# A change to a kernel

A Trainium2 kernel in raw Bass. Each change is traced through the code before it is run; then its result is given, and at the end why.

## The inputs

From the reference program:

~~~python
kernel_name = 'mk_decoder_preln_d1_seqx_r8_e352e4'
~~~

The reference program's inputs, by name, type and shape:

~~~text
x: float32 [64, 64, 128]
ctx_1024: float32 [64, 64, 128]
L0_attn_Wq: float32 [128, 128]
L0_attn_bq: float32 [128]
L0_attn_Wk: float32 [128, 128]
L0_attn_bk: float32 [128]
L0_attn_Wv: float32 [128, 128]
L0_attn_bv: float32 [128]
L0_attn_Wo: float32 [128, 128]
L0_attn_bo: float32 [128]
L0_attn_rel_key: float32 [256, 8]
L0_xattn_Wq: float32 [128, 128]
L0_xattn_bq: float32 [128]
L0_xattn_Wk: float32 [128, 128]
L0_xattn_bk: float32 [128]
L0_xattn_Wv: float32 [128, 128]
L0_xattn_bv: float32 [128]
L0_xattn_Wo: float32 [128, 128]
L0_xattn_bo: float32 [128]
L0_ffn_Wg: float32 [8, 128]
L0_ffn_bg: float32 [8]
L0_ffn_W1: float32 [8, 64, 128]
L0_ffn_W2: float32 [8, 128, 64]
~~~

## The kernel

This version passes the check below. Parts that the changes do not touch are left out, as marked.

~~~python
import concourse.bass as bass
import concourse.mybir as mybir
from concourse.alu_op_type import AluOpType as ALU
F32 = mybir.dt.float32
BF16 = mybir.dt.bfloat16
U32 = mybir.dt.uint32
ACT = mybir.ActivationFunctionType
AX = mybir.AxisListType
B, S, D = 64, 64, 128
H, HD = 16, 8
HP = H // 2
NPAIR = B // 2
CP = 4
NCH = NPAIR // CP
CT = CP * 128
HALF = CT // 2
SC = H * S
E, R = 8, 64
NC4 = E * R // 128
TOPK = 2
LORA = 2.0
EPS = 1e-5
NEG = -1.0e30
NSPLIT = 3
NPROD = 6
RUNS = ((0, 3, 0), (3, 2, 1), (5, 1, 2))
KROWS = 64 + NPROD * HD
VW = 18
def build(nc, x_in, ctx_in, w, out):
    from contextlib import ExitStack
    ctx = ExitStack()
    with ctx:
        def sb(name, shape, dt=F32):
            return ctx.enter_context(nc.sbuf_tensor(name, shape, dt))
        def sem(name):
            return ctx.enter_context(nc.semaphore(name))
        X = sb("X", [128, NPAIR, D])
        ident = sb("ident", [128, 128])
        identb = sb("identb", [128, 128], BF16)
        maskneg = sb("maskneg", [128, S], BF16)
        ones = sb("ones", [1, 128])
        wall = sb("wall", [128, 2, 4, D])
        wt = {(n, a): wall[:, a - 1, k, :] for a in (1, 2) for k, n in enumerate("qkvo")}
# ... lines 44 to 60 left out
        V = sb("V", [128, NPAIR * 2, HP, VW])
# ... lines 62 to 67 left out
        qk = sb("qk", [128, 2, CT])
        qkr = sb("qkr", [128, 2, CT])
        parts = sb("parts", [128, 2, 2, NSPLIT, CT], BF16)
        relst = sb("relst", [128, 2, SC])
        relsh = sb("relsh", [128, 4, SC])
        cx = relst[:, 0, :].rearrange("p (s q d) -> p s q d", s=2, d=D)
        cxT = relst[:, 1, :].rearrange("p (s c) -> p s c", s=2)
        SS = sb("SS", [128, 2, H, S])
        negm = sb("negm", [128, 2, H])
        nhi = sb("nhi", [128, 2, H], BF16)
        nlo = sb("nlo", [128, 2, H], BF16)
        P = sb("P", [128, 2, SC])
        PT = sb("PT", [128, 2, SC])
        idle = sb("idle", [128, 1])
# ... lines 82 to 98 left out
        yst = relsh[:, 2, :].rearrange("p (s q d) -> p s q d", s=2, d=D)
        partD = nc.dram_tensor("parts_scratch", [2, NCH, 2, NSPLIT, 2, HD, H, HALF], BF16, kind="Internal")
        PART = 2 * 128 * HALF
        relD = nc.dram_tensor("rel_scratch", [NPAIR, 128, SC], F32, kind="Internal")
        ps = ctx.enter_context(nc.psum_tensor("ps", [128, 8, 512], F32))
        s_x0 = sem("s_x0")
        s_xr = sem("s_xr")
# ... lines 106 to 117 left out
        s_cst = sem("s_cst")
# ... lines 119 to 136 left out
        s_v1 = sem("s_v1")
        s_relp = sem("s_relp")
        s_re0 = sem("s_re0")
        s_re1 = sem("s_re1")
        s_rw = [sem(f"s_rw{h}") for h in range(2)]
        s_st = [sem(f"s_st{h}") for h in range(2)]
        s_rl = [sem(f"s_rl{h}") for h in range(4)]
        s_qk = sem("s_qk")
        s_add = sem("s_add")
        s_mx = sem("s_mx")
        s_sub = sem("s_sub")
        s_p = sem("s_p")
        s_t = sem("s_t")
# ... lines 150 to 157 left out
        c_dve = [sem(f"c_dve{n}") for n in range(5)]
# ... lines 159 to 172 left out
        def wait(eng, s, n):
            if isinstance(n, int) and n <= 0:
                return
            eng.wait_ge(s, n)
        def chunks(eng, body):
            for h in range(2):
                body(h, h, 0)
            with eng.Fori(1, NCH // 2) as i:
                for h in range(2):
                    body(i * 2 + h, h, i)
        def pipe(eng, body):
            body((0, 0, 0), None)
            body((1, 1, 0), (0, 0, 0))
            with eng.Fori(1, NCH // 2) as i:
                body((i * 2, 0, i), (i * 2 - 1, 1, i - 1))
                body((i * 2 + 1, 1, i), (i * 2, 0, i))
            body(None, (NCH - 1, 1, NCH // 2 - 1))
        def steps(eng, body, last):
            for u in range(8):
                body(u, u, 0)
            with eng.Fori(1, NPAIR // 8) as i:
                for u in range(8):
                    body(i * 8 + u, u, i)
            for u in range(last):
                body(NPAIR + u, u, None)
        def live(t, u, i, lag):
            if i is None:
                return u - lag < 0
            return not isinstance(t, int) or t >= lag
        def slot2(u):
            return u % 2
        RELBANK = ((6, 7), (1, 5))
        block = ctx.enter_context(nc.Block())
        @block.sync
        def _(sp):
# ... lines 208 to 211 left out
            sp.dma_start(brow[:, :, :], w["brow"]).then_inc(s_w1, 16)
            sp.dma_start(relrep[:, :], bass.AP(w["rel"].tensor, 0, [[S, HD], [0, H], [1, S]])).then_inc(s_rel, 16)
            sp.dma_start(X[:, CP:NPAIR, :], xv[:, CP:NPAIR, :]).then_inc(s_xr, 16)
            sp.dma_start(wall[:, 1, :, :], w["W"][1]).then_inc(s_w2, 16)
            sp.dma_start(wg[:, :], w["Wg"]).then_inc(s_w2, 16)
# ... lines 217 to 221 left out
            for a in (1, 2):
                n0 = (a - 1) * NCH
                def load_stack(c, h):
                    wait(sp, s_qk, (c - 1) * CP + (a - 1) * NPAIR)
                    base = ((a - 1) * NCH + c) * 2 * NSPLIT * PART
                    for par in range(2):
# ... lines 228 to 236 left out
                                         ).then_inc(s_st[h], 16)
                def load_rel(t, k):
                    wait(sp, s_add, t - 3)
                    src = bass.AP(relD, t * 128 * SC + (S - 1), [[64 * SC, 2], [SC - 1, 64], [1, SC]])
                    sp.dma_start(relsh[:, k, :], src).then_inc(s_rl[k], 16)
                def project(lead, follow):
                    if lead and a == 2:
                        c, h, k = lead
                        wait(sp, s_ctp, c - 1)
                        sp.dma_start(cx[:, h, :, :], ctxv[:, bass.ds(c * CP, CP), :]).then_inc(s_ctx[h], 16)
                    if not follow:
                        return
                    c, h, k = follow
                    wait(sp, s_q3, c + 1 + n0)
                    wait(sp, s_k3, c + 1 + n0)
                    for z in range(2):
                        sp.dma_start(
                            bass.AP(partD, (((a - 1) * NCH + c) * 2 + z) * NSPLIT * PART,
                                    [[HALF, 128], [128 * HALF, NSPLIT * 2], [1, HALF]]),
                            parts[:, h, z, :, :].rearrange("p s (b c) -> p (s b) c", b=2)).then_inc(s_pw[h], 16)
                    if a == 1:
                        for r in range(CP):
                            t = c * CP + r
                            wait(sp, s_re0, t + 1)
                            wait(sp, s_re1, t + 1)
                            sp.dma_start(bass.AP(relD, t * 128 * SC, [[SC, 128], [1, SC]]),
                                         relst[:, r % 2, :]).then_inc(s_rw[r % 2], 16)
                    if isinstance(c, int) and c == 0:
                        if a == 1:
                            sp.wait_ge(s_sz, 2)
                        sp.wait_ge(s_pw[h], 32 * (n0 // 2 + 1))
                        load_stack(c, h)
                        if a == 1:
                            for q in range(2):
                                sp.wait_ge(s_rw[q], 32)
                            for r in range(CP):
                                load_rel(r, r)
# ... lines 274 to 277 left out
                if a == 1:
                    for h in range(2):
                        sp.wait_ge(s_rw[h], 16 * (NPAIR // 2))
                def attend(c, h):
                    if a == 1:
                        for r in range(CP):
                            load_rel((c + 1) * CP + r, r)
                    load_stack(c + 2, h)
# ... lines 286 to 291 left out
            def store(c, h, i):
                wait(sp, s_y, c + 1)
                outv = out.rearrange("(q b) s d -> (b s) q d", b=2)
                sp.dma_start(outv[:, bass.ds(c * CP, CP), :], yst[:, h, :, :]).then_inc(s_out[h], 16)
            chunks(sp, store)
            for h in range(2):
                sp.wait_ge(s_out[h], 16 * (NCH // 2))
        @block.gpsimd
        def _(pool):
            g = nc.gpsimd
            g.memset(ident[:, :], 0.0).then_inc(s_ms, 1)
            g.memset(maskneg[:, :], 0.0).then_inc(s_ms, 1)
            g.memset(ones[:, :], 1.0).then_inc(s_ms, 1)
            g.memset(nhalf[:, :], -0.5).then_inc(s_ms, 1)
            g.memset(ecst[:, :], 2.718281828459045).then_inc(s_ms, 1)
            g.iota(iota8[:, :], pattern=[[1, E]], base=0, channel_multiplier=0,
                   allow_small_or_imprecise_dtypes=True).then_inc(s_ms, 1)
            pool.wait_ge(s_ms, 6)
            g.affine_select(out=ident[:, :], in_=ident[:, :], compare_op=ALU.not_equal, fill=1.0,
                            base=0, pattern=[[-1, 128]], channel_multiplier=1).then_inc(s_cst, 1)
            for par in range(2):
                pool.wait_ge(s_cst, 1 + par)
                v = maskneg[par * 64:par * 64 + 64, :]
                g.affine_select(out=v, in_=v, compare_op=ALU.is_ge, fill=NEG, base=0,
                                pattern=[[-1, S]], channel_multiplier=1).then_inc(s_cst, 1)
            pool.wait_ge(s_cst, 3)
            g.tensor_copy(identb[:, :], ident[:, :]).then_inc(s_cst, 1)
            def power(n):
                wait(pool, s_stat, n + 1)
                g.tensor_tensor(rstd[:, :], veps[:, :], nhalf[:, :], ALU.pow).then_inc(s_rstd, 1)
            for a in (1, 2):
                n0 = (a - 1) * NCH
                def project(lead, follow):
                    if lead:
                        c, h, k = lead
                        power(c + n0)
                        if a == 1 and isinstance(c, int) and c == 0:
                            g.memset(Qst[:, :, :, :, :].rearrange("p a b c d -> p (a b c d)").bitcast(F32),
                                     0.0).then_inc(s_sz, 1)
                            g.memset(Kst[:, :, :, :].rearrange("p a b c -> p (a b c)").bitcast(F32),
                                     0.0).then_inc(s_sz, 1)
                    if follow:
                        c, h, k = follow
                        if a == 2 and not (isinstance(c, int) and c == 0):
                            third_part(c - 1, 1 - h)
                        wait(pool, s_qf, 2 * (c + n0 + 1))
                        wait(pool, s_q3, c + n0)
                        g.tensor_tensor(qkr[:, 0, :], qk[:, 0, :], parts[:, h, 0, 0, :],
                                        ALU.subtract).then_inc(s_r, 1)
                        if a == 1:
                            third_part(c, h)
                def third_part(c, h):
                    wait(pool, s_p2, c + n0 + 1)
                    g.tensor_tensor(parts[:, h, 0, 2, :], qkr[:, 0, :], parts[:, h, 0, 1, :],
                                    ALU.subtract).then_inc(s_q3, 1)
                pipe(pool, project)
                if a == 2:
                    third_part(NCH - 1, 1)
                def attend(t, u, i):
                    if u % 4 == 1:
                        wait(pool, s_xn, n0 + NCH)
                        if a == 1 and isinstance(t, int):
                            pool.wait_ge(s_bo, 1)
                        xs = X[:, bass.ds(t - 1, CP), :]
                        g.tensor_tensor(xs, xs, borep[:, a - 1:a, :].broadcast_to([128, CP, D]),
                                        ALU.add).then_inc(s_xb, 1)
                    if a == 1:
                        wait(pool, s_mx, t + 1)
                        v = SS[:, slot2(u), :, :]
                        g.tensor_tensor(v, v, negm[:, slot2(u), :].unsqueeze(2).broadcast_to([128, H, S]),
                                        ALU.add).then_inc(s_sub, 1)
                steps(pool, attend, 0)
            def ffn(c, h, i):
                power(c + 2 * NCH)
                wait(pool, s_dg, c + 1)
                g.tensor_tensor(egate[:, :], ecst[:, :], dgate[:, :], ALU.pow).then_inc(s_eg, 1)
            chunks(pool, ffn)
        @block.scalar
        def _(act):
            A = nc.scalar
            act.wait_ge(s_w1, NW1)
            for a in (1, 2):
                n0 = (a - 1) * NCH
                t0 = (a - 1) * NPAIR
                def project(lead, follow):
                    if follow:
                        c, h, k = follow
                        wait(act, s_qkp, c + n0 + 1)
                        qv = ps[:, 2, :].rearrange("p (q b i) -> p b i q", b=2, i=S)
                        wait(act, s_r, c + n0)
                        if a == 1:
                            wait(act, s_relp, c * CP)
                        A.activation(qk[:, 0, :].rearrange("p (b i q) -> p b i q", b=2, i=S), qv,
                                     ACT.Identity, bias=bcol[:, a - 1, 0:1]).then_inc(s_qf, 1)
                        wait(act, s_pw[h], 32 * (k + n0 // 2))
                        wait(act, s_qf, 2 * (c + n0) + 1)
                        A.copy(parts[:, h, 0, 0, :], qk[:, 0, :]).then_inc(s_qf, 1)
                        if a == 1 and isinstance(c, int) and c == 0:
                            act.wait_ge(s_vz, 3)
                        wait(act, s_vp, c + n0 + 1)
                        A.copy(V[0:64, bass.ds(c * 2 * CP, 2 * CP), :, 0:HD],
                               ps[0:64, 4, :].rearrange("p (b g d) -> p b g d", g=HP, d=HD)).then_inc(s_v0, 1)
                    def second_part(c, h):
                        wait(act, s_r, c + n0 + 1)
                        A.copy(parts[:, h, 0, 1, :], qkr[:, 0, :]).then_inc(s_p2, 1)
                    def copy_relative(c, rs):
                        for r in rs:
                            t = c * CP + r
                            wait(act, s_relp, t + 1)
                            wait(act, s_rw[r % 2], (c * 2 + r // 2) * 16)
                            A.copy(relst[:, r % 2, 0:512], ps[:, RELBANK[r % 2][0], :]).then_inc(s_re0, 1)
                    if follow and a == 1:
                        second_part(follow[0], follow[1])
                        copy_relative(follow[0], (0, 1))
                    if lead:
                        c, h, k = lead
                        wait(act, s_xtp, c + n0 + 1)
                        wait(act, s_vp, c + n0 - 1)
                        A.copy(xnT[:, h, :], ps[:, 0, :]).then_inc(s_xnT, 1)
                        if a == 2:
                            wait(act, s_ctp, c + 1)
                            A.copy(cxT[:, h, :], ps[:, 1, :]).then_inc(s_cxT, 1)
                    if follow and a == 1:
                        copy_relative(follow[0], (2, 3))
                    if follow and a == 2:
                        second_part(follow[0], follow[1])
                if a == 2:
                    act.wait_ge(s_pv, NPAIR)
                pipe(act, project)
                def attend(t, u, i):
                    if live(t, u, i, 1):
                        v = (u - 1) % 2
                        wait(act, s_t, 2 * (t + t0 - 2))
                        if a == 1:
                            wait(act, s_sub, t)
                            A.activation(P[:, v, :], SS[:, v, :, :].rearrange("p h j -> p (h j)"), ACT.Exp,
                                         scale=HD ** -0.5).then_inc(s_p, 1)
                        else:
                            wait(act, s_sub, t + t0)
                            A.activation(P[:, v, :], ps[:, 2 * v:2 * v + 2, :].rearrange("p k c -> p (k c)"),
                                         ACT.Exp).then_inc(s_p, 1)
                    if live(t, u, i, 2):
                        wait(act, s_t, 2 * (t + t0 - 2) + 1)
                        wait(act, s_pv, t + t0 - 3)
                        A.copy(PT[:, u % 2, 0:512], ps[:, 4, :]).then_inc(s_e0, 1)
                        wait(act, s_t, 2 * (t + t0 - 1))
                        A.copy(PT[:, u % 2, 512:1024], ps[:, 5, :]).then_inc(s_e1, 1)
                    if u % 4 == 3 and live(t, u, i, 4):
                        c = (t + t0 - 3)
                        if isinstance(t, int):
                            cn = (t + t0 - 3) // 4
                        else:
                            cn = i * 2 + (u - 3) // 4 + (a - 1) * NCH
                        wait(act, s_ot, cn)
                        A.copy(onT[:, :], ps[:, 7, :]).then_inc(s_onT, 1)
                steps(act, attend, 4)
            act.wait_ge(s_w2, NW2)
            A.copy(selb[:, :], selw[:, :]).then_inc(s_selb, 1)
            def ffn(lead, follow):
                def ranks(c, r):
                    wait(act, s_h, 4 * c + r + 1)
                    wait(act, s_hw, 4 * c + r - 1)
                    A.activation(hg[:, r % 2, :], ps[:, 4 + r % 2, :], ACT.Gelu).then_inc(s_g, 1)
                if follow:
                    c = follow[0]
                    wait(act, s_cfp, c + 1)
                    wait(act, s_hb, 4 * c)
                    A.copy(coefT[:, :], ps[0:NSPLIT * E, 2, 0:CT // 2].bitcast(BF16)).then_inc(s_cfT, 1)
                    ranks(c, 0)
                    ranks(c, 1)
                if lead:
                    c, h, k = lead
                    wait(act, s_xtp, c + 2 * NCH + 1)
                    wait(act, s_h, 4 * (c - 1))
                    A.copy(xnT[:, h, :], ps[:, 0, :]).then_inc(s_xnT, 1)
                if follow:
                    ranks(follow[0], 2)
                    ranks(follow[0], 3)
            pipe(act, ffn)
        @block.vector
        def _(dve):
            v = nc.vector
            def clear_v():
                v.memset(V[:, :, :, :], 0.0).then_inc(s_vz, 1)
                dve.wait_ge(s_vz, 1)
                v.memset(V[0:64, :, :, 2 * HD:2 * HD + 1], 1.0).then_inc(s_vz, 1)
                v.memset(V[64:128, :, :, 2 * HD + 1:VW], 1.0).then_inc(s_vz, 1)
            class Chain:
                def __init__(self, s, per):
                    self.s, self.per, self.n, self.base = s, per, 0, 0
                def at(self, i):
                    self.base, self.n = (i * self.per if i is not None else self.base), 0 if i is not None else self.n
                def link(self, ins):
                    ins.then_inc(self.s, 1)
                    self.n += 1
                    dve.wait_ge(self.s, self.base + self.n)
            def stats(n, c, ch):
                if isinstance(n, int) and n <= 1:
                    dve.wait_ge((s_x0, s_xr)[n], 16)
                wait(dve, s_rstd, n)
                for k in range(CP):
                    last = v.bn_stats(st6[:, k, :], X[:, c * CP + k, :])
                ch.link(last)
                v.memset(idle[:, :], 0.0)
                for k in range(CP):
                    last = v.bn_aggr(mv[:, k, :], st6[:, k, :])
                ch.link(last)
                v.tensor_scalar(veps[:, :], mv[:, :, 1], EPS, None, ALU.add).then_inc(s_stat, 1)
            def norm(n, c):
                wait(dve, s_rstd, n + 1)
                wait(dve, s_xtp, n)
                for k in range(CP):
                    last = v.tensor_scalar(xn[:, k, :], X[:, c * CP + k, :], mv[:, k, 0:1], rstd[:, k:k + 1],
                                           ALU.subtract, ALU.mult)
                last.then_inc(s_xn, 1)
            for a in (1, 2):
# ... lines 508 to 510 left out
                def project(lead, follow):
                    if lead:
                        c, h, k = lead
                        if h == 0:
                            chp.at(k)
                        if a == 2:
                            dve.wait_ge(s_x, c + 1)
                        stats(c + n0, c, chp)
                        if a == 2 or not follow:
                            norm(c + n0, c)
                    if follow:
                        c, h, k = follow
                        wait(dve, s_qkp, c + n0 + 1)
                        kv = ps[:, 3, :].rearrange("p (q b i) -> p b q i", b=2, i=S)
                        v.tensor_scalar(qk[:, 1, :].rearrange("p (b q i) -> p b q i", b=2, i=S), kv,
                                        bcol[:, a - 1, 1:2], None, ALU.add).then_inc(s_kf, 1)
                        wait(dve, s_pw[h], 32 * (k + n0 // 2))
                        dve.wait_ge(s_kf, 4 * (c + n0) + 1)
                        v.tensor_copy(parts[:, h, 1, 0, :], qk[:, 1, :]).then_inc(s_kf, 1)
                        dve.wait_ge(s_kf, 4 * (c + n0) + 2)
                        v.tensor_tensor(qkr[:, 1, :], qk[:, 1, :], parts[:, h, 1, 0, :],
                                        ALU.subtract).then_inc(s_kf, 1)
                        dve.wait_ge(s_kf, 4 * (c + n0) + 3)
                        v.tensor_copy(parts[:, h, 1, 1, :], qkr[:, 1, :]).then_inc(s_kf, 1)
                        dve.wait_ge(s_kf, 4 * (c + n0) + 4)
                        v.tensor_tensor(parts[:, h, 1, 2, :], qkr[:, 1, :], parts[:, h, 1, 1, :],
                                        ALU.subtract).then_inc(s_k3, 1)
                    if lead:
                        c, h, k = lead
                        if a == 1 and isinstance(c, int) and c == 0:
                            clear_v()
                            dve.wait_ge(s_cst, 4)
                            v.tensor_reduce(headrow[:, :], ident[:, :].rearrange("p (d h) -> p h d", h=H), AX.X,
                                            ALU.add).then_inc(s_head, 1)
                            dve.wait_ge(s_head, 1)
                            dve.wait_ge(s_rel, 16)
                            v.tensor_tensor(relw[:, :, :], relrep[:, :].unsqueeze(1).broadcast_to([128, H, S]),
                                            headrow[:, :].unsqueeze(2).broadcast_to([128, H, S]),
                                            ALU.mult).then_inc(s_relw, 1)
                            dve.wait_ge(s_bop, 1)
                            v.tensor_copy(borep[:, :, :].rearrange("p a d -> p (a d)"),
                                          ps[:, 7, 0:2 * D]).then_inc(s_bo, 1)
                            dve.wait_ge(s_w1, NW1)
                    if follow:
                        c, h, k = follow
                        if lead and a == 1:
                            norm(lead[0], lead[0])
                        wait(dve, s_vp, c + n0 + 1)
                        v.tensor_copy(V[64:128, bass.ds(c * 2 * CP, 2 * CP), :, HD:2 * HD],
                                      ps[64:128, 4, :].rearrange("p (b g d) -> p b g d", g=HP, d=HD)).then_inc(s_v1, 1)
                        if a == 1:
                            for r in range(CP):
                                t = c * CP + r
                                wait(dve, s_relp, t + 1)
                                wait(dve, s_rw[r % 2], (c * 2 + r // 2) * 16)
                                v.tensor_copy(relst[:, r % 2, 512:1024], ps[:, RELBANK[r % 2][1], :]).then_inc(s_re1, 1)
                if a == 2:
                    dve.wait_ge(s_pv, NPAIR)
                pipe(dve, project)
                def attend(t, u, i):
                    if live(t, u, i, 0):
                        z = u % 2
                        wait(dve, s_qk, t + t0 + 1)
                        if a == 1:
                            wait(dve, s_p, t - 1)
                            dve.wait_ge(s_rl[u % 4], 16 * (i * 2 + u // 4 + 1))
                            v.tensor_tensor(SS[:, z, :, :].rearrange("p h j -> p (h j)"),
                                            ps[:, 2 * z:2 * z + 2, :].rearrange("p k c -> p (k c)"),
                                            relsh[:, u % 4, :], ALU.add).then_inc(s_add, 1)
                            wait(dve, s_add, t + 1)
                            wait(dve, s_sub, t - 1)
                            v.tensor_reduce(negm[:, z, :], SS[:, z, :, :], AX.X, ALU.max, negate=True).then_inc(s_mx, 1)
                        else:
                            wait(dve, s_sub, t + t0 - 1)
                            v.tensor_reduce(negm[:, z, :],
                                            ps[:, 2 * z:2 * z + 2, :].rearrange("p k (h j) -> p (k h) j", j=S),
                                            AX.X, ALU.max, negate=True).then_inc(c_dve[2], 1)
                            wait(dve, c_dve[2], 2 * t + 1)
                            v.tensor_copy(nhi[:, z, :], negm[:, z, :]).then_inc(c_dve[2], 1)
                            wait(dve, c_dve[2], 2 * t + 2)
                            v.tensor_tensor(nlo[:, z, :], negm[:, z, :], nhi[:, z, :], ALU.subtract).then_inc(s_mx, 1)
                    if live(t, u, i, 3):
                        wait(dve, s_pv, t + t0 - 2)
                        O = ps[:, 6, 0:HP * 2 * VW].rearrange("p (g b w) -> p g b w", b=2, w=VW)
                        v.reciprocal(rden[:, :].rearrange("p (g h) -> p g h", h=2),
                                     O[:, :, 0, 2 * HD:VW]).then_inc(c_dve[3], 1)
                        dve.wait_ge(c_dve[3], t + t0 - 2)
                        k = (u - 3) % 4
                        cs = ((u - 3) % 8) // 4
                        if k == 0 and (a == 2 or not isinstance(t, int) or t >= 11):
                            if isinstance(t, int):
                                cn = (t + t0 - 3) // 4
                            else:
                                cn = i * 2 + (u - 3) // 4 + (a - 1) * NCH
                            wait(dve, s_ot, cn - 1)
                        for par in range(2):
                            q = slice(par * 64, par * 64 + 64)
                            v.tensor_tensor(on[q, cs, k, :].rearrange("p (g h d) -> p g h d", h=2, d=HD),
                                            O[q, :, par, 0:2 * HD].rearrange("p g (h d) -> p g h d", d=HD),
                                            rden[q, :].rearrange("p (g h) -> p g h", h=2).unsqueeze(3)
                                            .broadcast_to([64, HP, 2, HD]), ALU.mult).then_inc(s_on, 1)
                    if u % 4 == 0 and live(t, u, i, 5):
                        if isinstance(t, int):
                            cl = (t - 8) // 4 if t >= 8 else t // 4 - 2
                            cl = t // 4 - 2
                        else:
                            cl = i * 2 + u // 4 - 2
                        if isinstance(cl, int) and cl < 0:
                            return
                        wait(dve, s_xb, cl + n0 + 1)
                        wait(dve, s_wo, cl + n0 + 1)
                        xs = X[:, bass.ds(cl * CP, CP), :].rearrange("p q d -> p (q d)")
                        v.tensor_tensor(xs, xs, ps[:, 7, :], ALU.add).then_inc(s_x, 1)
# ... lines 624 to 658 left out
            def weight(c, k):
                wait(dve, s_g, 4 * c + k + 1)
                wait(dve, s_hb, 4 * c + k + 1)
                wait(dve, s_yo, 4 * c + k - 1)
                v.tensor_tensor(hw[:, k % 2, :], ps[:, 3 if k % 2 else 6, :], hg[:, k % 2, :],
                                ALU.mult).then_inc(s_hw, 1)
            def residual(c, h, k):
                wait(dve, s_yo, 4 * c + 4)
                wait(dve, s_out[h], 16 * k)
                v.scalar_tensor_tensor(yst[:, h, :, :].rearrange("p q d -> p (q d)"), ps[:, 7, :], LORA,
                                       X[:, bass.ds(c * CP, CP), :].rearrange("p q d -> p (q d)"),
                                       ALU.mult, ALU.add).then_inc(s_y, 1)
            def ffn(lead, follow):
                if lead:
                    c, h, k = lead
                    if h == 0:
                        chf.at(k)
                    dve.wait_ge(s_x, c + NCH + 1)
                    stats(c + 2 * NCH, c, chf)
                if follow:
                    c, h, k = follow
                    if not (isinstance(c, int) and c == 0):
                        residual(c - 1, 1 - h, k - (1 - h))
                if lead:
                    norm(lead[0] + 2 * NCH, lead[0])
                if follow:
                    weight(c, 0)
                    weight(c, 1)
                if lead:
                    experts(lead[0])
                if follow:
                    weight(c, 2)
                if lead:
                    gates(lead[0])
                if follow:
                    weight(c, 3)
            pipe(dve, ffn)
            residual(NCH - 1, 1, NCH // 2 - 1)
        @block.tensor
        def _(pe):
            m = nc.tensor
            pe.wait_ge(s_cst, 4)
            def output_biases():
                pe.wait_ge(s_w1, NW1)
                pe.wait_ge(s_w2, NW2)
                for a in (1, 2):
                    o = ps[:, 7, (a - 1) * D:a * D]
                    m.matmul(o, bcol[:, a - 1, 2:3].broadcast_to([128, 128]), wt["o", a], start=True, stop=False)
                    last = m.matmul(o, ones[0:1, :], brow[0:1, a - 1, :], start=False, stop=True)
                last.then_inc(s_bop, 1)
            def transpose_chunk(bank, src, s_ready):
                for k in range(CP):
                    last = m.transpose(ps[:, bank, k * 128:(k + 1) * 128], src[:, k, :], ident[:, :])
                last.then_inc(s_ready, 1)
            for a in (1, 2):
                n0 = (a - 1) * NCH
                t0 = (a - 1) * NPAIR
                if a == 2:
                    pe.wait_ge(s_add, NPAIR)
                    pe.wait_ge(s_e0, NPAIR)
                src = xnT if a == 1 else cxT
                def transposes(c, h, k):
                    n = c + n0
                    wait(pe, s_xn, n + 1)
                    wait(pe, s_xnT, n)
                    transpose_chunk(0, xn, s_xtp)
                    if a == 2:
                        pe.wait_ge(s_ctx[h], 16 * (k + 1))
                        wait(pe, s_cxT, c)
                        transpose_chunk(1, cx[:, h, :, :], s_ctp)
# ... lines 729 to 760 left out
                def project(lead, follow):
                    if follow:
                        queries_keys_values(*follow[:2])
                    if follow and a == 1:
                        relative(follow[0], (0, 1))
                    if lead:
                        transposes(*lead)
                        if a == 1 and isinstance(lead[0], int) and lead[0] == 0:
                            output_biases()
                    if follow and a == 1:
                        relative(follow[0], (2, 3))
# ... lines 772 to 776 left out
                if a == 1:
                    pe.wait_ge(s_re0, NPAIR)
                    pe.wait_ge(s_re1, NPAIR)
                def attend(t, u, i):
                    if live(t, u, i, 0):
                        z = u % 2
                        if u % 4 == 0:
                            pe.wait_ge(s_st[u // 4], 16 * 4 * len(RUNS) * (i + 1 + (a - 1) * NCH // 2))
                        wait(pe, s_add if a == 1 else s_p, t + (0 if a == 1 else t0) - 1)
                        for b in range(2):
                            if a == 1:
                                m.matmul(ps[:, 2 * z + b, :], identb[:, :],
                                         maskneg[:, :].unsqueeze(1).broadcast_to([128, HP, S]),
                                         start=True, stop=False, skip_group_check=True)
                            for h in range(HP):
                                k = (u % 4) * S
                                last = m.matmul(ps[:, 2 * z + b, h * S:(h + 1) * S],
                                                Qst[0:KROWS, u // 4, b * HP + h, :, :]
                                                .rearrange("p b (i q) -> p q (b i)", q=CP)[:, u % 4, :],
                                                Kst[0:KROWS, u // 4, b * HP + h, k:k + S],
                                                start=(a == 2 and h == 0), stop=(a == 1 and h == HP - 1),
                                                skip_group_check=True)
                        last.then_inc(s_qk, 1)
                    if a == 2 and live(t, u, i, 1):
                        z = (u - 1) % 2
                        wait(pe, s_mx, t + t0)
                        for b in range(2):
                            for part in (nhi, nlo):
                                last = m.matmul(ps[:, 2 * z + b, :], identb[:, :],
                                                part[:, z, b * HP:(b + 1) * HP].unsqueeze(2).broadcast_to([128, HP, S]),
                                                start=False, stop=(part is nlo), skip_group_check=True)
                        last.then_inc(s_sub, 1)
                    if live(t, u, i, 2):
                        z = u % 2
                        wait(pe, s_p, t + t0 - 1)
                        for b in range(2):
                            wait(pe, (s_e0, s_e1)[b], t + t0 - 2)
                            for k in range(4):
                                last = m.transpose(ps[:, 4 + b, k * 128:(k + 1) * 128],
                                                   P[:, z, (b * 4 + k) * 128:(b * 4 + k + 1) * 128], ident[:, :])
                            last.then_inc(s_t, 1)
                    if live(t, u, i, 3):
                        z = (u - 3) % 2
                        wait(pe, s_e0, t + t0 - 2)
                        wait(pe, s_e1, t + t0 - 2)
                        wait(pe, s_on, 2 * (t + t0 - 3))
                        for g in range(HP):
                            last = m.matmul(ps[:, 6, g * 2 * VW:(g + 1) * 2 * VW], PT[:, z, g * 128:(g + 1) * 128],
# ... lines 825 to 845 left out
                                            wt["o", a], start=True, stop=True)
                        last.then_inc(s_wo, 1)
                steps(pe, attend, 5)
            pe.wait_ge(s_p, 2 * NPAIR)
            pe.wait_ge(s_e1, 2 * NPAIR)
            pe.wait_ge(s_on, 4 * NPAIR)
            pe.wait_ge(s_selb, 1)
            def up(c, h, k):
                wait(pe, s_g, 4 * c + k - 1)
                m.matmul(ps[:, 4 + k % 2, :], w1[:, k * 128:(k + 1) * 128], xnT[:, h, :],
                         start=True, stop=True).then_inc(s_h, 1)
            def transposes(c, h):
                n = c + 2 * NCH
                wait(pe, s_xn, n + 1)
                wait(pe, s_xnT, n)
                transpose_chunk(0, xn, s_xtp)
            def logits(c, h):
                wait(pe, s_xnT, c + 2 * NCH + 1)
                wait(pe, s_dg, c)
                m.matmul(ps[:, 1, 0:CP * E], ones[0:1, :], bg[0:1, :].unsqueeze(1).broadcast_to([1, CP, E]),
                         start=True, stop=False, skip_group_check=True)
                for k in range(CP):
                    last = m.matmul(ps[:, 1, k * E:(k + 1) * E], xnT[:, h, k * 128:(k + 1) * 128], wg[:, :],
                                    start=False, stop=(k == CP - 1), skip_group_check=True)
                last.then_inc(s_lgp, 1)
            def spread(c):
                wait(pe, s_cf, c + 1)
                wait(pe, s_cfT, c)
                for k in range(CP):
                    last = m.transpose(ps[0:NSPLIT * E, 2, k * 64:(k + 1) * 64].bitcast(BF16),
                                       coefp[:, k, :, :].rearrange("p s e -> p (s e)"), identb[:, :])
                last.then_inc(s_cfp, 1)
                wait(pe, s_cfT, c + 1)
            def gate_rows(c, k):
                wait(pe, s_hw, 4 * c + k - 1)
                m.matmul(ps[:, 3 if k % 2 else 6, :], selb[:, k * 128:(k + 1) * 128], coefT[:, :],
                         start=True, stop=True).then_inc(s_hb, 1)
            def down(c, k):
                wait(pe, s_hw, 4 * c + k + 1)
                if k == 0:
                    if isinstance(c, int) and c == 0:
                        pe.wait_ge(s_x, 2 * NCH)
                    wait(pe, s_y, c)
                for q in range(CP):
                    last = m.matmul(ps[:, 7, q * 128:(q + 1) * 128], hw[:, k % 2, q * 128:(q + 1) * 128],
                                    w2[:, k, :], start=(k == 0 and q == 0), stop=(k == NC4 - 1),
                                    skip_group_check=True)
                last.then_inc(s_yo, 1)
            def ffn(lead, follow):
                if follow:
                    c, h = follow[:2]
                    up(c, h, 0)
                    spread(c)
                    gate_rows(c, 0)
                    up(c, h, 1)
                if lead:
                    transposes(*lead[:2])
                if follow:
                    gate_rows(c, 1)
                    up(c, h, 2)
                if lead:
                    logits(*lead[:2])
                if follow:
                    down(c, 0)
                    gate_rows(c, 2)
                    up(c, h, 3)
                    down(c, 1)
                    gate_rows(c, 3)
                    down(c, 2)
                    down(c, 3)
            pipe(pe, ffn)
def kernel(**inputs):
# ... lines 918 to 922 left out
    def put(name, a):
        a = np.ascontiguousarray(a)
        arrays["in_" + name] = a
        return nc.dram_tensor("in_" + name, a.shape, mybir.dt.from_np(a.dtype), kind="ExternalInput").ap()
# ... lines 927 to 930 left out
    def dh(m):
        return m.reshape(*m.shape[:-1], H, HD).swapaxes(-1, -2).reshape(m.shape)
    order = {"q": dh, "k": dh, "v": lambda m: m, "o": lambda m: m}
    W = np.stack([np.stack([order[n](g[f"L0_attn_W{n}"]) for n in "qkvo"], 1),
# ... lines 935 to 939 left out
    w["sel"] = put("sel", np.tile(np.repeat(np.eye(E, dtype=np.float32), R, axis=1), (NSPLIT, 1)))
# ... lines 941 to 945 left out
    out = nc.dram_tensor("out", (B, S, D), F32, kind="ExternalOutput").ap()
# ... lines 947 to 950 left out
~~~

## The check

Each version is built for the chip and then run in the instruction-level simulator with its race detector on. The run must end, and the outputs must be finite and agree with the reference within bounds. A version can fail by a data race, a semaphore race, a deadlock, NaN or inf, wrong values, a read of memory that it has not written, or a refusal by the build. The simulator fills memory that was never written with NaN and refuses most reads of bytes that still belong to an earlier tile.

## Change 1, to the kernel above

~~~diff
--- before.py
+++ after.py
@@ -37,7 +37,7 @@
         X = sb("X", [128, NPAIR, D])
         ident = sb("ident", [128, 128])
         identb = sb("identb", [128, 128], BF16)
-        maskneg = sb("maskneg", [128, S], BF16)
+        maskneg = sb("maskneg", [128, S])
         ones = sb("ones", [1, 128])
         wall = sb("wall", [128, 2, 4, D])
         wt = {(n, a): wall[:, a - 1, k, :] for a in (1, 2) for k, n in enumerate("qkvo")}
@@ -68,14 +68,12 @@
         qk = sb("qk", [128, 2, CT])
         qkr = sb("qkr", [128, 2, CT])
         parts = sb("parts", [128, 2, 2, NSPLIT, CT], BF16)
-        relst = sb("relst", [128, 2, SC])
+        relst = sb("relst", [128, 2, SC + 1])
         relsh = sb("relsh", [128, 4, SC])
-        cx = relst[:, 0, :].rearrange("p (s q d) -> p s q d", s=2, d=D)
-        cxT = relst[:, 1, :].rearrange("p (s c) -> p s c", s=2)
+        cx = relst[:, 0, 0:SC].rearrange("p (s q d) -> p s q d", s=2, d=D)
+        cxT = relst[:, 1, 0:SC].rearrange("p (s c) -> p s c", s=2)
         SS = sb("SS", [128, 2, H, S])
         negm = sb("negm", [128, 2, H])
-        nhi = sb("nhi", [128, 2, H], BF16)
-        nlo = sb("nlo", [128, 2, H], BF16)
         P = sb("P", [128, 2, SC])
         PT = sb("PT", [128, 2, SC])
         idle = sb("idle", [128, 1])
@@ -99,7 +97,7 @@
         yst = relsh[:, 2, :].rearrange("p (s q d) -> p s q d", s=2, d=D)
         partD = nc.dram_tensor("parts_scratch", [2, NCH, 2, NSPLIT, 2, HD, H, HALF], BF16, kind="Internal")
         PART = 2 * 128 * HALF
-        relD = nc.dram_tensor("rel_scratch", [NPAIR, 128, SC], F32, kind="Internal")
+        relD = nc.dram_tensor("rel_scratch", [NPAIR, 128, SC + 1], F32, kind="Internal")
         ps = ctx.enter_context(nc.psum_tensor("ps", [128, 8, 512], F32))
         s_x0 = sem("s_x0")
         s_xr = sem("s_xr")
@@ -137,12 +135,14 @@
         s_v1 = sem("s_v1")
         s_relp = sem("s_relp")
         s_re0 = sem("s_re0")
+        s_rm = sem("s_rm")
         s_re1 = sem("s_re1")
         s_rw = [sem(f"s_rw{h}") for h in range(2)]
         s_st = [sem(f"s_st{h}") for h in range(2)]
         s_rl = [sem(f"s_rl{h}") for h in range(4)]
         s_qk = sem("s_qk")
         s_add = sem("s_add")
+        s_sc = sem("s_sc")
         s_mx = sem("s_mx")
         s_sub = sem("s_sub")
         s_p = sem("s_p")
@@ -237,7 +237,7 @@
                                          ).then_inc(s_st[h], 16)
                 def load_rel(t, k):
                     wait(sp, s_add, t - 3)
-                    src = bass.AP(relD, t * 128 * SC + (S - 1), [[64 * SC, 2], [SC - 1, 64], [1, SC]])
+                    src = bass.AP(relD, t * 128 * (SC + 1) + (S - 1), [[64 * (SC + 1), 2], [SC, 64], [1, SC]])
                     sp.dma_start(relsh[:, k, :], src).then_inc(s_rl[k], 16)
                 def project(lead, follow):
                     if lead and a == 2:
@@ -257,9 +257,9 @@
                     if a == 1:
                         for r in range(CP):
                             t = c * CP + r
-                            wait(sp, s_re0, t + 1)
+                            wait(sp, s_rm, t + 1)
                             wait(sp, s_re1, t + 1)
-                            sp.dma_start(bass.AP(relD, t * 128 * SC, [[SC, 128], [1, SC]]),
+                            sp.dma_start(bass.AP(relD, t * 128 * (SC + 1), [[SC + 1, 128], [1, SC + 1]]),
                                          relst[:, r % 2, :]).then_inc(s_rw[r % 2], 16)
                     if isinstance(c, int) and c == 0:
                         if a == 1:
@@ -312,15 +312,17 @@
             for par in range(2):
                 pool.wait_ge(s_cst, 1 + par)
                 v = maskneg[par * 64:par * 64 + 64, :]
-                g.affine_select(out=v, in_=v, compare_op=ALU.is_ge, fill=NEG, base=0,
-                                pattern=[[-1, S]], channel_multiplier=1).then_inc(s_cst, 1)
+                g.affine_select(out=v, in_=v, compare_op=ALU.is_ge, fill=NEG, base=1 - S,
+                                pattern=[[1, S]], channel_multiplier=1).then_inc(s_cst, 1)
             pool.wait_ge(s_cst, 3)
             g.tensor_copy(identb[:, :], ident[:, :]).then_inc(s_cst, 1)
+            g.memset(relst[:, :, SC:SC + 1], NEG).then_inc(s_cst, 1)
             def power(n):
                 wait(pool, s_stat, n + 1)
                 g.tensor_tensor(rstd[:, :], veps[:, :], nhalf[:, :], ALU.pow).then_inc(s_rstd, 1)
             for a in (1, 2):
                 n0 = (a - 1) * NCH
+                t0 = (a - 1) * NPAIR
                 def project(lead, follow):
                     if lead:
                         c, h, k = lead
@@ -340,6 +342,12 @@
                                         ALU.subtract).then_inc(s_r, 1)
                         if a == 1:
                             third_part(c, h)
+                            for r in range(CP):
+                                t = c * CP + r
+                                wait(pool, s_re0, t + 1)
+                                o = relst[:, r % 2, 0:512].rearrange("p (h j) -> p h j", j=S)
+                                g.tensor_tensor(o, o, maskneg[:, :].unsqueeze(1).broadcast_to([128, HP, S]),
+                                                ALU.add).then_inc(s_rm, 1)
                 def third_part(c, h):
                     wait(pool, s_p2, c + n0 + 1)
                     g.tensor_tensor(parts[:, h, 0, 2, :], qkr[:, 0, :], parts[:, h, 0, 1, :],
@@ -355,11 +363,12 @@
                         xs = X[:, bass.ds(t - 1, CP), :]
                         g.tensor_tensor(xs, xs, borep[:, a - 1:a, :].broadcast_to([128, CP, D]),
                                         ALU.add).then_inc(s_xb, 1)
-                    if a == 1:
-                        wait(pool, s_mx, t + 1)
-                        v = SS[:, slot2(u), :, :]
-                        g.tensor_tensor(v, v, negm[:, slot2(u), :].unsqueeze(2).broadcast_to([128, H, S]),
-                                        ALU.add).then_inc(s_sub, 1)
+                    wait(pool, s_mx, t + t0 + 1)
+                    if a == 2:
+                        wait(pool, s_sc, t + 1)
+                    v = SS[:, slot2(u), :, :]
+                    g.tensor_tensor(v, v, negm[:, slot2(u), :].unsqueeze(2).broadcast_to([128, H, S]),
+                                    ALU.add).then_inc(s_sub, 1)
                 steps(pool, attend, 0)
             def ffn(c, h, i):
                 power(c + 2 * NCH)
@@ -419,17 +428,17 @@
                     act.wait_ge(s_pv, NPAIR)
                 pipe(act, project)
                 def attend(t, u, i):
+                    if a == 2 and live(t, u, i, 0):
+                        wait(act, s_qk, t + t0 + 1)
+                        wait(act, s_p, t + t0 - 1)
+                        A.copy(SS[:, u % 2, :, :].rearrange("p h j -> p (h j)"),
+                               ps[:, 2 * (u % 2):2 * (u % 2) + 2, :].rearrange("p k c -> p (k c)")).then_inc(s_sc, 1)
                     if live(t, u, i, 1):
                         v = (u - 1) % 2
                         wait(act, s_t, 2 * (t + t0 - 2))
-                        if a == 1:
-                            wait(act, s_sub, t)
-                            A.activation(P[:, v, :], SS[:, v, :, :].rearrange("p h j -> p (h j)"), ACT.Exp,
-                                         scale=HD ** -0.5).then_inc(s_p, 1)
-                        else:
-                            wait(act, s_sub, t + t0)
-                            A.activation(P[:, v, :], ps[:, 2 * v:2 * v + 2, :].rearrange("p k c -> p (k c)"),
-                                         ACT.Exp).then_inc(s_p, 1)
+                        wait(act, s_sub, t + t0)
+                        A.activation(P[:, v, :], SS[:, v, :, :].rearrange("p h j -> p (h j)"), ACT.Exp,
+                                     scale=HD ** -0.5 if a == 1 else 1.0).then_inc(s_p, 1)
                     if live(t, u, i, 2):
                         wait(act, s_t, 2 * (t + t0 - 2) + 1)
                         wait(act, s_pv, t + t0 - 3)
@@ -539,7 +548,7 @@
                         c, h, k = lead
                         if a == 1 and isinstance(c, int) and c == 0:
                             clear_v()
-                            dve.wait_ge(s_cst, 4)
+                            dve.wait_ge(s_cst, 5)
                             v.tensor_reduce(headrow[:, :], ident[:, :].rearrange("p (d h) -> p h d", h=H), AX.X,
                                             ALU.add).then_inc(s_head, 1)
                             dve.wait_ge(s_head, 1)
@@ -563,7 +572,10 @@
                                 t = c * CP + r
                                 wait(dve, s_relp, t + 1)
                                 wait(dve, s_rw[r % 2], (c * 2 + r // 2) * 16)
-                                v.tensor_copy(relst[:, r % 2, 512:1024], ps[:, RELBANK[r % 2][1], :]).then_inc(s_re1, 1)
+                                v.tensor_tensor(relst[:, r % 2, 512:1024].rearrange("p (h j) -> p h j", j=S),
+                                                ps[:, RELBANK[r % 2][1], :].rearrange("p (h j) -> p h j", j=S),
+                                                maskneg[:, :].unsqueeze(1).broadcast_to([128, HP, S]),
+                                                ALU.add).then_inc(s_re1, 1)
                 if a == 2:
                     dve.wait_ge(s_pv, NPAIR)
                 pipe(dve, project)
@@ -584,11 +596,7 @@
                             wait(dve, s_sub, t + t0 - 1)
                             v.tensor_reduce(negm[:, z, :],
                                             ps[:, 2 * z:2 * z + 2, :].rearrange("p k (h j) -> p (k h) j", j=S),
-                                            AX.X, ALU.max, negate=True).then_inc(c_dve[2], 1)
-                            wait(dve, c_dve[2], 2 * t + 1)
-                            v.tensor_copy(nhi[:, z, :], negm[:, z, :]).then_inc(c_dve[2], 1)
-                            wait(dve, c_dve[2], 2 * t + 2)
-                            v.tensor_tensor(nlo[:, z, :], negm[:, z, :], nhi[:, z, :], ALU.subtract).then_inc(s_mx, 1)
+                                            AX.X, ALU.max, negate=True).then_inc(s_mx, 1)
                     if live(t, u, i, 3):
                         wait(dve, s_pv, t + t0 - 2)
                         O = ps[:, 6, 0:HP * 2 * VW].rearrange("p (g b w) -> p g b w", b=2, w=VW)
@@ -697,7 +705,7 @@
         @block.tensor
         def _(pe):
             m = nc.tensor
-            pe.wait_ge(s_cst, 4)
+            pe.wait_ge(s_cst, 5)
             def output_biases():
                 pe.wait_ge(s_w1, NW1)
                 pe.wait_ge(s_w2, NW2)
@@ -782,30 +790,21 @@
                         z = u % 2
                         if u % 4 == 0:
                             pe.wait_ge(s_st[u // 4], 16 * 4 * len(RUNS) * (i + 1 + (a - 1) * NCH // 2))
-                        wait(pe, s_add if a == 1 else s_p, t + (0 if a == 1 else t0) - 1)
+                        if a == 1:
+                            wait(pe, s_add, t - 1)
+                        else:
+                            wait(pe, s_mx, t + t0 - 1)
+                            wait(pe, s_sc, t - 1)
                         for b in range(2):
-                            if a == 1:
-                                m.matmul(ps[:, 2 * z + b, :], identb[:, :],
-                                         maskneg[:, :].unsqueeze(1).broadcast_to([128, HP, S]),
-                                         start=True, stop=False, skip_group_check=True)
                             for h in range(HP):
                                 k = (u % 4) * S
                                 last = m.matmul(ps[:, 2 * z + b, h * S:(h + 1) * S],
                                                 Qst[0:KROWS, u // 4, b * HP + h, :, :]
                                                 .rearrange("p b (i q) -> p q (b i)", q=CP)[:, u % 4, :],
                                                 Kst[0:KROWS, u // 4, b * HP + h, k:k + S],
-                                                start=(a == 2 and h == 0), stop=(a == 1 and h == HP - 1),
+                                                start=(h == 0), stop=(h == HP - 1),
                                                 skip_group_check=True)
                         last.then_inc(s_qk, 1)
-                    if a == 2 and live(t, u, i, 1):
-                        z = (u - 1) % 2
-                        wait(pe, s_mx, t + t0)
-                        for b in range(2):
-                            for part in (nhi, nlo):
-                                last = m.matmul(ps[:, 2 * z + b, :], identb[:, :],
-                                                part[:, z, b * HP:(b + 1) * HP].unsqueeze(2).broadcast_to([128, HP, S]),
-                                                start=False, stop=(part is nlo), skip_group_check=True)
-                        last.then_inc(s_sub, 1)
                     if live(t, u, i, 2):
                         z = u % 2
                         wait(pe, s_p, t + t0 - 1)
@@ -846,7 +845,8 @@
                                             wt["o", a], start=True, stop=True)
                         last.then_inc(s_wo, 1)
                 steps(pe, attend, 5)
-            pe.wait_ge(s_p, 2 * NPAIR)
+            pe.wait_ge(s_sc, NPAIR)
+            pe.wait_ge(s_mx, 2 * NPAIR)
             pe.wait_ge(s_e1, 2 * NPAIR)
             pe.wait_ge(s_on, 4 * NPAIR)
             pe.wait_ge(s_selb, 1)
~~~

### Trace

1. Hunks in order.
- `maskneg` becomes F32; `relst` and `relD` rows grow to SC+1 = 1025; `cx` and `cxT` take `0:SC`; `nhi` and `nlo` go.
- New semaphores `s_rm` and `s_sc`.
- `load_rel` uses pitch SC+1 and step SC; the store to `relD` waits on `s_rm`.
- `affine_select` gets base 1-S and pattern +1; a memset of the pad column makes `s_cst` end at 5.
- GpSimd adds the mask to `relst[..., 0:512]`; VectorE adds it to `512:1024` while evacuating.
- GpSimd subtracts the max in both layers. In layer 2 ScalarE copies banks 2z and 2z+1 to `SS`.
- VectorE drops the hi/lo split. TensorE drops the mask matmuls and the max matmuls, and the waits around banks 0..3 change.

2. Does the skewed read still give the right elements? Partition i of a half reads from i\*1024 + 63 + m, and row i starts at i\*1025, so the column is 63 - i + m. With m = 64h + j and j <= i this is position 63-i+j of head h. With j > i it is position j-i-1 of head h+1, at most 62-i. The select keeps p + j - 63 >= 0, so positions 0..62-i hold NEG. For h = 15, j = i+1 reads column 1024, the pad; j = i+2 and up reads row i+1 from 0 to 61-i, which row i+1 masks (below 62-i). Row 63 has no j > i. The last address is 64\*1025 + 63\*1024 + 63 + 1023 = 131198, below 128\*1025 = 131200. The mask is exact.

3. Who writes the pad and the mask before use? Pool waits `s_cst` 3 before the copy, so both halves of `maskneg` are complete before its own reads. VectorE waits `s_cst` 5 in the c = 0 lead, before its first mask add. SP stores `relst` after `wait(sp, s_re1, t + 1)`, and VectorE's increment comes behind that wait, so the pad memset is ordered. Each wait at 5 needs all five increments, so neither of the last two can stand in for the other. Layer 2 slices `0:SC`; offset 1025\*4 = 4100 bytes is a multiple of 4.

4. Is the in-place mask add ordered with both neighbours? Pool waits `s_re0` t+1 and increments `s_rm`; SP waits `s_rm` t+1. ScalarE rewrites slot r%2 only after `s_rw[r % 2]` reaches (2c + r//2)\*16. For c = 0, r = 2 that is 16, the store of t = 0. VectorE writes the other half under the same wait.

5. Can this add deadlock? Pool in the body with lead c+1 runs `power(c+1)` before its follow, so VectorE's `norm`, TensorE's transposes and ScalarE's `xnT` copy do not wait on the adds. Pairs 2 and 3 need the stores of pairs 0 and 1, which need Pool adds 0 and 1 and VectorE's halves; those come earlier in each program. `power(c+2)` follows adds of chunk c, whose inputs need only `power(c+1)`. No cycle appears in the printed lines; the body of `relative` is left out.

6. Layer 1 scores: `start=(h == 0)` clears the bank's bits and the later heads write disjoint columns with clear bits, so they overwrite, as the Trainium skill's PSUM page describes. Each bank is reused at `s_add` t-1, meaning pair t-2 has been added. Values hold: NEG plus a score stays near -1e30 and its exponent is 0.

7. Layer 2 counts, t0 = 32. At t = 0 the TensorE waits are `s_mx` 31 and `s_sc` -1 (skipped). At t = 10 they are 41 and 9: reduce and copy of t = 8 done, the last users of these banks. At t = 31 they are 62 and 30. The `SS` slot: the copy waits `s_p` t+31, so exp of t-2 has ended. `negm`: the reduce waits `s_sub` t+31, so the subtraction of t-2 has ended. Pool waits both `s_mx` t+33 and `s_sc` t+1. ScalarE's exp of t-1 waits `s_sub` t+32. The ring is copy t, exp t-1, transposes t-2; it advances. The tail skips lag 0 because `u - 0 < 0` is false. At the FFN, `s_sc` 32 and `s_mx` 64 equal the totals.

8. Who reads banks 2z and 2z+1 in layer 2, and when? ScalarE: `wait(act, s_qk, t + t0 + 1)`, `wait(act, s_p, t + t0 - 1)`, then `A.copy(SS..., ps[:, 2 * (u % 2):...])`. VectorE: `wait(dve, s_qk, t + t0 + 1)`, `wait(dve, s_sub, t + t0 - 1)`, then `tensor_reduce(... ps[:, 2 * z:2 * z + 2, :] ...)`. For t = 0 these are `s_qk` 33 on both, with `s_p` 31 and `s_sub` 31 already met by layer 1. Both engines are released by the same increment and stream 1024 columns of banks 0 and 1 on all 128 partitions. For t = 1 it is `s_qk` 34 and banks 2 and 3.

9. Does any other line separate them? The reduce does not wait on `s_sc`, and the copy does not wait on `s_mx`; Pool joins them only afterwards. `s_p` 31+t and `s_sub` 31+t concern pair t-2. So the reads are unordered in both directions, every pair. By content, read against read is harmless, but the Trainium skill's PSUM page says that ScalarE and VectorE reading one bank × quadrant together raise `PSUM_COLLISION` and return wrong data. Hardware does not stall one of them.

10. Is such a pair present elsewhere? Bank 4 for V is read by both, but by partitions 0:64 and 64:128, different quadrants. `RELBANK` gives ScalarE banks 6 and 1 and VectorE 7 and 5. Projection uses bank 2 for ScalarE and 3 for VectorE. In the old layer 2, TensorE's max matmuls stood between the reduce (`s_mx`) and ScalarE's exp (`s_sub`). ScalarE's new copy reads the banks without that order, so the exposure is new.

11. Remaining checks: GpSimd operands are all SBUF; the VectorE mask add has one PSUM input. Space grows by about 8 bytes. `s_sub` now has a single incrementing engine.

12. Weighing: the mask layout, counts and rings close. The one fault is the unordered ScalarE copy and VectorE reduce on banks 2z and 2z+1 from the first pair of layer 2, on every schedule released together by `s_qk`. A PSUM bank conflict is forecast; the remaining doubt is whether the detector counts two reads.

Verdict before the run: it fails with a data race (chance of passing: 24 in 100).

### Result

The version failed with a data race.

~~~text
PsumBankConflict: PSUM bank conflict (core 0): DVE READ(ps) and the earlier Activation READ(ps) both use PSUM bank 0, partitions 0-31, and nothing orders them: the earlier instruction is Activation instruction #225 and engine DVE is only synchronized with Activation instructions through #223.
Prior Instruction I-1666 : ACT TensorCopy wait:S[s_p]>=31 out=[dt.float32@SS_set:[[2048, 128], [1, 1024]]] in=[dt.float32@ps_set:[[4096, 128], [1, 1024]]]  update:S[s_sc]++1
Current Instruction I-2906 : DVE TensorReduce wait:S[s_sub]>=31 out=[dt.float32@negm_set:[[32, 128], [1, 16]]] in=[dt.float32@ps_set:[[4096, 128], [64, 16], [1, 64]]] op=AluOpType.max axis=AxisListType.X negate=True  update:S[s_mx]++1
~~~

## Trying a fix

Steps 8 and 9 found this fault. The message's Activation #225, with `s_p` 31, is layer 2's copy at t = 0; the DVE reduce, with `s_sub` 31, is the same pair. VectorE is synchronized only through #223. The reduce needs that pair's `s_sc` count.

~~~diff
--- before.py
+++ after.py
@@ -595,4 +595,5 @@
                         else:
                             wait(dve, s_sub, t + t0 - 1)
+                            wait(dve, s_sc, t + 1)
                             v.tensor_reduce(negm[:, z, :],
                                             ps[:, 2 * z:2 * z + 2, :].rearrange("p k (h j) -> p (k h) j", j=S),
~~~

`s_sc` reaches t + 1 when ScalarE's copy of pair t completes, so the reduce follows it, and TensorE already waits for both before reusing the banks. The copy needs only scores of t and exp of t - 2, neither of which needs reduce t, so the printed waits show no cycle. Only ScalarE raises `s_sc`. Left-out lines that might use `SS` during layer 2, or a second fault hidden by the abort, remain the risk. Chance of passing: 80 in 100.

The patched version passed the check.

The run confirms that the added `s_sc` wait cures the fault without a deadlock; the patched version was not run on a chip. The reduce still reads PSUM. The patch gives up the overlap of two reads of one pair, which was not allowed, and it also puts the reduce of t behind whatever the copy of t waits for, exp of t - 2 included. "The copy needs only scores of t and exp of t - 2" leaves out program order: ScalarE's `PT` and `onT` copies of the step before come first. No hunk of the change is proven alone.

## Why change 1 failed

The deciding rule is in the message and on the Trainium skill's PSUM page: two engines on one bank × quadrant at the same time collide, reads included. Before the change, ScalarE's `Exp` read the banks after `s_sub`, which TensorE raised behind `s_mx`, and so after the reduce, through `c_dve[2]`. By that page a chip that overlaps the two raises `PSUM_COLLISION` and mostly returns wrong data; this kernel on a chip: not run.

The trace in hindsight. The forecast was right, and by the true cause. Steps 8 and 9 decided it, and they hold; step 10 names the order that was lost.

The recount agrees: last address 131198 below 131200, `s_mx` 41 and `s_sc` 9 at t = 10, space growth of 8 bytes.

The result settles the doubt left in step 12, whether the detector counts two reads. Step 5 left the body of `relative` open; the patched version ran to its end under the check, so no deadlock showed there.

To carry over. When a change gives one of TensorE, ScalarE and VectorE a new access, read or write, to a PSUM bank × quadrant that another of them also accesses, look for a chain of semaphore waits that orders the two. When an instruction between two such accesses is removed, check whether its waits were what ordered them.
